# A change to a kernel

A Trainium2 kernel in raw Bass. Each change is traced through the code before it is run; then its result is given, and at the end why.

## The inputs

From the reference program:

~~~python
kernel_name = 'mk_decoder_preln_d1_seqx_r4_0ad0e3'
~~~

The reference program's inputs, by name, type and shape:

~~~text
x: float32 [8, 512, 256]
ctx_512: float32 [8, 512, 128]
L0_attn_W_qkv: float32 [768, 256]
L0_attn_b_qkv: float32 [768]
L0_attn_W_out: float32 [256, 256]
L0_attn_b_out: float32 [256]
L0_xattn_Wk: float32 [256, 256]
L0_xattn_bk: float32 [256]
L0_xattn_Wq: float32 [256, 256]
L0_xattn_bq: float32 [256]
L0_xattn_Wv: float32 [256, 256]
L0_xattn_bv: float32 [256]
L0_xattn_Wck: float32 [128, 256]
L0_xattn_bck: float32 [256]
L0_xattn_Wcq: float32 [256, 256]
L0_xattn_bcq: float32 [256]
L0_xattn_Wcv: float32 [128, 256]
L0_xattn_bcv: float32 [256]
L0_xattn_Wp: float32 [256, 256]
L0_xattn_bp: float32 [256]
L0_ffn_Wg: float32 [256, 16]
L0_ffn_w1: float32 [16, 256, 1024]
L0_ffn_w2: float32 [16, 1024, 256]
~~~

## The kernel

This version passes the check below. Parts that the changes do not touch are left out, as marked.

~~~python
from contextlib import ExitStack
import numpy as np
import concourse.bass as bass
from concourse import mybir
F32 = mybir.dt.float32
F16 = mybir.dt.float16
BF16 = mybir.dt.bfloat16
U32 = mybir.dt.uint32
ALU = mybir.AluOpType
ACT = mybir.ActivationFunctionType
AX_X = mybir.AxisListType.X
P = 128
NB, T, D, DC = 8, 512, 256, 128
H, HD = 16, 16
TT = T // P
FT = D // P
GH = 4
# ... lines 18 to 22 left out
E, CAP, F = 16, NB * T // 16, 1024
FF = F // P
PART = 64
STACK = 3 * HD
MROWS = STACK + 2
PAIRS = H // 2
S_BANKS = ((1, 2), (0, 1), (2, 0)) * 10 + ((1, 2), (1, 0))
WSCALE = 16.0
MSCALE = 1024.0
# ... lines 32 to 42 left out
class Body:
    def __init__(self, kind, prev, nxt, nx2, n, dn=0, route=False):
        self.kind, self.prev, self.nxt, self.nx2, self.route = kind, prev, nxt, nx2, route
# ... lines 46 to 49 left out
        self.ln_steps = (2, 4, 5, 6) if kind else (2, 3, 4, 5)
        self.route_steps = (11, 14, 16, 17) if kind else (12, 13, 14, 15)
        self.chain_slots = (22, 23, 24, 25, 26) if kind else (22, 23, 23, 25, 25)
        self.recip_slot, self.norm_slot = (7, 9) if kind else (5, 6)
        self.load_slots = ((2, 3, 6, 7, 8, 9, 10, 11) if nxt == "A" else (1, 2, 3, 6, 7, 8, 9, 10)) if kind else (2, 2, 3, 3, 4, 4, 5, 5)
# ... lines 55 to 61 stand in the diff
            else self.base[sem] + k
    def batch(self, ahead=0):
        n = self.n + ahead
        if n < NB:
            return n + self.dn * self.i if self.dn else n
        b = (n - NB) // 2
        return b + (self.dn // 2) * self.i if self.dn else b
    def counts(self):
# ... lines 70 to 86 left out
        ln = int(self.nx2 in ("A", "B"))
        rt = int(self.route)
        c["bn_done"] = c["ln_var"] = c["ln_rstd"] = c["ln_out"] = ln + rt
        c["ln_step"] = 3 * (ln + rt)
        c["x_bias"] = ln
        c["xT_out"] = c["xT_lo"] = 2 * ln
        c["ctx_in"] = 16 * int(self.nx2 == "C")
        c["ctxT_out"] = c["ctxT_lo"] = int(self.nx2 == "C")
# ... lines 95 to 101 stand in the diff
        c["v_out"] = 4 if prep else 0
        c["x_out"] = 2 if self.fin else 0
        c["zT_out"] = 2 * rt
        c["route_dve"] = ROUTE_STEPS * rt
# ... lines 106 to 110 left out
    def av(self, t):
        kind = self.kind if t >= 3 else self.prev
# ... lines 113 to 116 left out
        first = q_from(kind, unit % 8 // 2)
# ... lines 118 to 121 left out
    def jobs(self):
        out = []
        if self.nxt:
            out += [(0 if self.kind else 2, "v", 0), (2 if self.kind else 4, "v", 1), (29, "negmax", 0)]
        if self.kind:
# ... lines 127 to 133 stand in the diff
            out += [(7, "ctxT", 0), (9, "proj", 0), (11, "proj", 1), (14, "proj", 2), (17, "proj", 3)]
        if self.fin:
            out += [(25 if self.nx2 == "A" else 24, "out", 0), (28, "out", 1)] if self.kind else [(8, "out", 0), (9, "out", 1)]
        if self.route:
            out += [(19, "zT", 0), (20, "zT", 1), (22, "logits", 0), (25, "count", 0)]
# ... lines 139 to 146 stand in the diff
            return "negmax_rows", (j if j else 4) if self.kind else 1
        return {"xT": ("xT_lo", j + 1), "ctxT": ("ctxT_lo", 1), "zT": ("zT_out", j + 1), "v": ("v_out", 2 * j + 2),
                "out": ("x_out", j + 1), "logits": ("route_dve", 2),
                "count": ("route_dve", 12)}[name]
# ... lines 151 to 153 left out
def plan():
    blocks = [
# ... lines 156 to 161 left out
        (1, [Body("B", "A", "C", "B", 8)]),
        (1, [Body("C", "B", "B", "C", 9)]),
        (1, [b for n in range(10, 22, 2) for b in (Body("B", "C", "C", "B", n), Body("C", "B", "B", "C", n + 1, route=True))]),
        (1, [Body("B", "C", "C", None, 22)]),
        (1, [Body("C", "B", None, None, 23, route=True)]),
# ... lines 167 to 172 stand in the diff
            for s, k in b.counts().items():
                b.base[s] = total.get(s, 0) + cycle.get(s, 0)
# ... lines 175 to 191 left out
def need(eng, sem, value):
    if not isinstance(value, int) or value > 0:
        eng.wait_ge(sem, value)
def build(nc, a):
    blocks, total = plan()
    ctx = ExitStack()
    with ctx:
        def sb(name, shape, dt):
            return ctx.enter_context(nc.sbuf_tensor(name, shape, dt))
        def sem(name):
            return ctx.enter_context(nc.semaphore(name))
# ... lines 203 to 206 left out
        psS = ctx.enter_context(nc.psum_tensor("psS", [P, RING_S, T], F32))
        psK = ctx.enter_context(nc.psum_tensor("psK", [P, RING_K, T], F32))
        psO = ctx.enter_context(nc.psum_tensor("psO", [P, T], F32))
        psM = ctx.enter_context(nc.psum_tensor("psM", [P, T], F32))
        X = sb("X", [P, NB, TT * D], F32)
        stack = sb("stack", [P, 2, 2, PAIRS * T], F16)
        spare = sb("spare", [P, 8192], F32)
        probs = sb("probs", [P, P_RING, 2, T], F32)
        V = sb("V", [P, 2, TT, H * 2 * HD], F32)
        parts = sb("parts", [P, 2, FT, 2, T], F16)
        xn = sb("xn", [P, TT, D], F32)
        xT = sb("xT", [P, 2, FT, T], F16)
        U = sb("U", [P, 2, T], F32)
# ... lines 220 to 229 left out
        shared = sb("shared", [P, 3072 + 1536], F32)
        rope_cs = shared[:, 0:1024].rearrange("p (s t) -> p s t", s=2)
# ... lines 232 to 237 stand in the diff
        ctxT = shared[:, 1536:2048].bitcast(F16).rearrange("p (a t) -> p a t", a=2)
        zT = shared[:, 2048:3072].rearrange("p (f t) -> p f t", f=FT)
# ... lines 240 to 265 left out
        raw_qkv = raw[:, 0:1536].rearrange("p (k n) -> p k n", k=FT)
# ... lines 267 to 274 left out
        zeros = spare[:, 0:2048]
        mconst = spare[0:2, 2048:2048 + PAIRS * T // 2].bitcast(F16)
# ... lines 277 to 287 left out
        psH = [psS[:, 0, :], psS[:, 1, :], psS[:, 2, :], psK[:, 0, :]]
        psY = [psK[:, 1, :], psK[:, 2, :]]
        psR = [psO[:, :], psM[:, :]]
# ... lines 291 to 298 stand in the diff
                                            for n in ("ew1_in", "ew2_in", "rows_in"))
        rowsT_done, rows_hi, rows_lo, hid_done, hid_hi, hid_lo, y_done, y_out, w1_hi, w1_lo, w2_hi, w2_lo = (
            sem(n) for n in ("rowsT_done", "rows_hi", "rows_lo", "hid_done", "hid_hi", "hid_lo", "y_done", "y_out",
                             "w1_hi", "w1_lo", "w2_hi", "w2_lo"))
        back_in, put_done = ([sem(f"{n}_{c}") for c in range(2)] for n in ("back_in", "put_done"))
# ... lines 304 to 312 left out
        def product(out, left, right, ks):
            steps = [(k, x, y) for k in ks for x, y in products]
            for k, x, y in steps:
                mm = nc.tensor.matmul(out, left(x, k), right(y, k), start=(k, x, y) == steps[0], stop=(k, x, y) == steps[-1])
            return mm
        def stack_of(parity, q_or_k):
            return stack[:, parity, q_or_k, :].rearrange("p (h t) -> p h t", h=PAIRS)
# ... lines 320 to 328 stand in the diff
            return t // 8 - 1 if b.kind and t > 2 and t % 8 == 2 else None
        def expert_hi(act, e, c, loaded, which):
# ... lines 331 to 338 left out
        block = ctx.enter_context(nc.Block())
        @block.sync
# ... lines 341 to 357 stand in the diff
                    sp.dma_start(raw_x[:, j, :, :], a[name].rearrange("(k p) n -> p k n", p=P)).then_inc(w_in, 16)
                sp.dma_start(raw_c[:, 0, :], a["L0_xattn_Wck"]).then_inc(w_in, 16)
                sp.dma_start(raw_c[:, 1, :], a["L0_xattn_Wcv"]).then_inc(w_in, 16)
                sp.dma_start(raw_p, a["L0_xattn_Wp"].rearrange("(k p) n -> p k n", p=P)).then_inc(w_in, 16)
                sp.dma_start(wg[:, :, :], a["L0_ffn_Wg"].rearrange("(k p) n -> p k n", p=P)).then_inc(w_in, 16)
            rows_flat, back_flat = (d.rearrange("(p r) d -> p (r d)", p=P) for d in (rows_dram, back_dram))
            def clear(k):
                dst = rows_flat if k < 16 else back_flat
                n = 512 if k < 32 else 64
                sp.dma_start(dst[:, 512 * (k % 16 if k < 32 else 16):][:, 0:n], zeros[:, 0:n]).then_inc(rows_zero, 16)
            for b in stretches(sp, blocks):
# ... lines 369 to 380 stand in the diff
                            for hh in range(2):
                                sp.dma_start(stack[PART * hh + STACK:PART * hh + MROWS, par, 1, :], mconst).then_inc(stack_set, 16)
                    if b.route and t == 14:
                        need(sp, s["x_out"], b.at("x_out", 2 if b.fin else 0))
                        gb = b.batch(-1) if b.kind is None else b.batch(-2)
                        sp.dma_start(a["out"][bass.ds(gb, 1)].rearrange("o (t p) d -> p (o t) d", p=P),
                                     X[:, bass.ds(gb, 1), :].rearrange("p o (t d) -> p (o t) d", t=TT)).then_inc(s["x_stored"], 16)
                    if t == 0 and b.nx2 == "C":
                        need(sp, s["ctxT_out"], b.at("ctxT_out"))
                        if b.n == 7:
                            sp.wait_ge(s["lo_out"], b.at("lo_out"))
                        sp.dma_start(ctx_sb, a["ctx"][bass.ds(b.batch(2), 1)].rearrange("o (t p) c -> p (o t) c", p=P)
                                     ).then_inc(s["ctx_in"], 16)
                    for slot, name, g in jobs:
                        if name == "negmax" and t == slot:
                            sp.wait_ge(s["negmax_rows"], b.at("negmax_rows", g if b.kind and g else (4 if b.kind else 1)))
                            for part in range(2):
                                sp.dma_start(stack_of(b.parity if g else np_, 0)[STACK + part::PART, 2 * g:2 * g + 2, :],
# ... lines 399 to 408 stand in the diff
                        mine = t > 2
# ... lines 410 to 413 left out
                        for ft in range(FT):
                            sp.dma_start(packed[2 * HD * g:2 * HD * (g + 1), ft, :],
                                         U[PART * ft + HD:PART * ft + 3 * HD, g % 2, :]).then_inc(s[f"packed_{g % 2}"], 16)
                            sp.dma_start(sums[PART * ft + HD * g:PART * ft + HD * (g + 1), :],
                                         U[PART * ft:PART * (ft + 1):3 * HD, g % 2, :]).then_inc(s[f"packed_{g % 2}"], 16)
# ... lines 419 to 436 left out
                    for slot, name, j in jobs:
# ... lines 438 to 444 stand in the diff
                                             parts[:, qk, ft, half, :]).then_inc(s["parts_stored"], 16)
# ... lines 446 to 478 left out
        def _(pe):
# ... lines 480 to 482 left out
            def keep_last(b, name, j):
# ... lines 484 to 489 left out
                if (name, j) == ("zT", 0):
# ... lines 491 to 493 left out
            def spare_bank(b, t):
# ... lines 495 to 506 stand in the diff
                for t in range(SLOTS):
                    av = b.av(t)
                    if av:
                        prev, unit, q0, q1, first = av
# ... lines 511 to 518 left out
                        for i in range(GH):
                            mm = nc.tensor.matmul(psO[32 * i:32 * i + 32, q0:q1], v_of(par)[:, kt, 2 * g + i % 2 + PAIRS * (i // 2), :],
# ... lines 521 to 554 left out
                    def exponents():
# ... lines 556 to 565 left out
                        for hh in range(2):
                            rows = slice(PART * hh, PART * hh + MROWS)
                            mm = nc.tensor.matmul(psK[:, banks[hh], q0:T], stack_of(b.parity, 1)[rows, hp, kt * P:(kt + 1) * P],
# ... lines 569 to 572 left out
                        if b.kind == "B":
# ... lines 574 to 577 left out
                            for hh in range(2):
                                rows = slice(PART * hh, PART * (hh + 1))
                                mm = nc.tensor.matmul(psK[:, banks[hh], q0:q0 + P], unit_b[rows, :], mask_k[rows, :], start=False,
                                                      stop=True, skip_group_check=True)
                                mm.then_inc(s["scores_k"], 1)
# ... lines 583 to 586 left out
                    for idx, (slot, name, j) in enumerate(jobs):
                        if slot != t:
                            continue
# ... lines 590 to 596 stand in the diff
                            route = name == "zT"
                            ln_no = int(b.nx2 in ("A", "B")) + 1 if route else 1
                            pe.wait_ge(s["ln_out"], b.at("ln_out", ln_no))
                            for tt in range(TT):
                                mm = nc.tensor.transpose(bank[:, tt * P:(tt + 1) * P], xn[:, tt, j * P:(j + 1) * P], ident)
                        elif name == "ctxT":
                            pe.wait_ge(s["ctx_in"], b.at("ctx_in", 16))
                            for tt in range(TT):
                                mm = nc.tensor.transpose(psM[:, tt * P:(tt + 1) * P], ctx_sb[:, tt, :], ident)
                        elif name == "proj":
                            ft, qk = j // 2, j % 2
                            if j == 0 and b.nx2 != "C":
                                pe.wait_ge(s["xT_lo"], b.at("xT_lo", 2))
                                if b.n < 0:
                                    pe.wait_ge(w_lo, 1)
                            if b.nx2 == "C" and qk == 1:
                                pe.wait_ge(s["ctxT_lo"], b.at("ctxT_lo", 1))
                                mm = product(psM[:, :], lambda x, k: wc[:, 0, x, ft * P:(ft + 1) * P],
                                             lambda y, k: ctxT[:, y, :], range(1))
                            else:
                                def w(x, k):
# ... lines 618 to 624 stand in the diff
                                out = psM[:, i * D:(i + 1) * D]
                                if b.nxt == "C":
                                    mm = product(out, lambda x, k: ctxT[:, x, tt * P:(tt + 1) * P], lambda y, k: wc[:, 1, y, :],
                                                 range(1))
                                    continue
                                mm = product(out, lambda x, k: xT[:, x, k, tt * P:(tt + 1) * P],
                                             lambda y, k: wqkv[:, y, k, 2 * D:3 * D] if b.nxt == "A" else wx[:, 2, y, k, :],
                                             range(FT))
                        elif name == "negmax":
# ... lines 634 to 636 left out
                            mm = nc.tensor.transpose(psM[0:TT * GH, 0:P], negmax[:, g % 2, :], ident)
                        elif name == "out":
                            pe.wait_ge(s["attn_out"], b.at("attn_out", FT if b.n == 24 else 1))
                            w = wo1 if b.fin == "A" else wp
                            for i in range(2):
                                tt = 2 * j + i
                                mm = product(bank[:, i * D:(i + 1) * D], lambda x, k: attn[:, x, k, tt * P:(tt + 1) * P],
                                             lambda y, k: w[:, y, k, :], range(FT))
                        elif name == "logits":
                            pe.wait_ge(s["zT_out"], b.at("zT_out", 2))
                            pe.wait_ge(w_in, 16 * 9)
                            for tt in range(TT):
                                for k in range(FT):
                                    mm = nc.tensor.matmul(psM[:, tt * E:(tt + 1) * E], zT[:, k, tt * P:(tt + 1) * P],
                                                          wg[:, k, :], start=k == 0, stop=k == FT - 1)
                        elif name == "count":
                            pe.wait_ge(s["onehot_out"], b.at("onehot_out", 1))
                            for tt in range(TT + 1):
                                for o in range(min(tt + 1, TT)):
                                    w = tri if o == tt else ones_bf[:, :]
                                    mm = nc.tensor.matmul(psM[:, tt * E:(tt + 1) * E], w, onehot[:, o * E:(o + 1) * E],
# ... lines 658 to 676 left out
            def hidden(e, c):
                pe.wait_ge(w1_lo, e + 1)
                pe.wait_ge(rows_lo, e + 1)
                for f2 in range(FF // 2):
                    need(pe, hid_lo, e * 4 + f2 - 3)
                    for i in range(2):
                        f = 2 * f2 + i
                        mm = product(psH[f2][:, i * CAP:(i + 1) * CAP], lambda x, k: w1_parts[c][:, x, k, f * P:(f + 1) * P],
                                     lambda y, k: rowsT[c][:, y, k, :], range(FT))
                    mm.then_inc(hid_done, 1)
            def output(e, c, free):
# ... lines 688 to 690 left out
                for st in range(2):
                    mm = product(psY[c][:, st * D:(st + 1) * D], lambda x, f: hT[c][:, x, f, st * P:(st + 1) * P],
# ... lines 693 to 711 left out
            output(E - 2, 0, E - 3)
            output(E - 1, 1, E - 2)
# ... lines 714 to 725 stand in the diff
                if b.n == 0:
# ... lines 727 to 733 stand in the diff
                    if b.n == 24 and t == b.attn_slot:
                        for ft in range(FT):
                            act.wait_ge(s["attn_sum"], b.at("attn_sum", ft + 1))
                            nc.scalar.copy(attn[:, 0, ft, :], recipB[:, ft, :]).then_inc(s["attn_hi"], 1)
                    elif b.fin and t == b.attn_slot:
                        act.wait_ge(*((s["attn_mul"], b.at("attn_mul", 1)) if b.fin == "A" else
                                      (s["attn_sum"], b.at("attn_sum", 1))))
                        need(act, s["x_out"], b.at("x_out"))
                        nc.scalar.copy(attn[:, 0, :, :], recipB[:, :, :]).then_inc(s["attn_hi"], 1)
# ... lines 743 to 769 left out
                    for idx, (slot, name, j) in enumerate(jobs):
                        if slot == t and name in ("xT", "zT", "ctxT", "proj", "negmax"):
                            act.wait_ge(s["jobs_done"], b.at("jobs_done", idx + 1))
                            if name == "xT":
                                need(act, s["v_out"], b.at("v_out"))
                                nc.scalar.copy(xT[:, 0, j, :], psM[:, :]).then_inc(s["xT_out"], 1)
                            elif name == "zT":
                                nc.scalar.copy(zT[:, j, :], job_bank(b, name, j)).then_inc(s["zT_out"], 1)
                            elif name == "ctxT":
                                nc.scalar.copy(ctxT[:, 0, :], psM[:, :]).then_inc(s["ctxT_out"], 1)
                            elif name == "proj":
# ... lines 781 to 788 stand in the diff
                                        need(act, s["parts_stored"], b.at("parts_stored"))
                                    nc.scalar.activation(parts[:, qk, ft, 0, :], psM[:, :], ACT.Identity, bias=bias
                                                         ).then_inc(s["hi_out"], 1)
                            else:
# ... lines 793 to 795 left out
                                nc.scalar.mul(mrows[:, 0, :], psM[0:TT * GH, 0:P], 1.0 / MSCALE).then_inc(s["negmax_hi"], 1)
                        if name == "proj" and b.nx2 == "A" and t == slot + (5 if b.n < 0 else 7):
# ... lines 798 to 804 stand in the diff
            def rows_high(e, c):
                act.wait_ge(rowsT_done, e + 1)
                need(act, hid_done, e * 4 - 4)
                nc.scalar.copy(rowsT[c][:, 0, :, :], psR[c].rearrange("p (m s) -> p m s", m=FT)).then_inc(rows_hi, 1)
# ... lines 809 to 814 left out
            def step(e, c, loaded, ahead=True):
# ... lines 816 to 834 left out
        def _(dve):
# ... lines 836 to 847 left out
            def layernorm(b, batch, t, steps, k):
                if t in steps[0:2]:
                    for tt in (0, 1) if t == steps[0] else (2, 3):
                        o = nc.vector.bn_stats(stats[:, tt, :], X[:, bass.ds(batch, 1), tt * D:(tt + 1) * D].rearrange("p o d -> p (o d)"))
                if t == steps[1]:
                    o.then_inc(s["bn_done"], 1)
                    need(dve, s["bn_done"], b.at("bn_done", k))
                    mean_e, ss_e, mean_o, ss_o = (stats[:, :, c] for c in (1, 2, 4, 5))
                    nc.vector.tensor_tensor(lnt[:, 0, :], mean_e, mean_o, ALU.add)
                    nc.vector.tensor_tensor(lnt[:, 1, :], mean_e, mean_o, ALU.subtract)
                    nc.vector.tensor_tensor(lnt[:, 2, :], ss_e, ss_o, ALU.add).then_inc(s["ln_step"], 1)
                    dve.wait_ge(s["ln_step"], b.at("ln_step", 3 * k - 2))
                    nc.vector.tensor_tensor(lnt[:, 3, :], lnt[:, 1, :], lnt[:, 1, :], ALU.mult).then_inc(s["ln_step"], 1)
                    nc.vector.tensor_scalar(lnt[:, 5, :], lnt[:, 0, :], 0.5, None, ALU.mult)
                    dve.wait_ge(s["ln_step"], b.at("ln_step", 3 * k - 1))
                    nc.vector.scalar_tensor_tensor(out=lnt[:, 4, :], in0=lnt[:, 3, :], scalar=D / 4.0, in1=lnt[:, 2, :],
                                                   op0=ALU.mult, op1=ALU.add).then_inc(s["ln_step"], 1)
                    dve.wait_ge(s["ln_step"], b.at("ln_step", 3 * k))
                    nc.vector.tensor_scalar(lnt[:, 6, :], lnt[:, 4, :], 1.0 / D, LN_EPS, ALU.mult, ALU.add
                                            ).then_inc(s["ln_var"], 1)
                if t in steps[2:4]:
                    dve.wait_ge(s["ln_rstd"], b.at("ln_rstd", k))
                    need(dve, s["scattered"], b.at("scattered"))
                    need(dve, s["xT_out"], b.at("xT_out", 2 * (k - 1)))
                    for tt in (0, 1) if t == steps[2] else (2, 3):
                        o = nc.vector.tensor_scalar(xn[:, tt, :], X[:, bass.ds(batch, 1), tt * D:(tt + 1) * D].rearrange("p o d -> p (o d)"),
                                                    lnt[:, 5, tt:tt + 1], rstd[:, tt:tt + 1], ALU.subtract, ALU.mult)
                if t == steps[3]:
                    o.then_inc(s["ln_out"], 1)
            for b in stretches(dve, blocks):
# ... lines 878 to 880 left out
                for t in range(SLOTS):
# ... lines 882 to 903 left out
                    if b.n == 24 and t == 5:
# ... lines 905 to 911 left out
                        for ft in range(FT):
                            nc.vector.tensor_tensor(recipB[:, ft, :], attn_b[:, ft, :], recipB[:, ft, :], ALU.add
                                                    ).then_inc(s["attn_sum"], 1)
                        for ft in range(FT):
                            dve.wait_ge(s["attn_hi"], b.at("attn_hi", ft + 1))
                            nc.vector.tensor_tensor(attn[:, 1, ft, :], recipB[:, ft, :], attn[:, 0, ft, :], ALU.subtract
# ... lines 918 to 932 stand in the diff
                        lo, hi = slice(0, PART), slice(PART, P)
# ... lines 934 to 943 left out
                        nc.vector.memset(mask_q[hi, hi], NEG).then_inc(cst_set, 1)
# ... lines 945 to 961 stand in the diff
                            continue
                        done = b.at("jobs_done", idx + 1)
                        if name == "proj" and b.nx2 != "A":
                            ft, qk = j // 2, j % 2
                            dve.wait_ge(s["hi_out"], b.at("hi_out", j + 1))
                            nc.vector.scalar_tensor_tensor(
                                out=parts[:, qk, ft, 1, :], in0=psM[:, :],
                                scalar=bias_qk[:, 2 * "ABC".index(b.nx2) + qk, ft:ft + 1], in1=parts[:, qk, ft, 0, :],
                                op0=ALU.add, op1=ALU.subtract).then_inc(s["lo_out"], 1)
# ... lines 971 to 1071 left out
            def step(e, c, loaded, put):
# ... lines 1073 to 1081 left out
            with dve.Fori(0, E // 2 - 2) as i:
                step(i * 2 + 3, 1, i * 16 + 32, i * 32 + 32)
                step(i * 2 + 4, 0, i * 16 + 32, i * 32 + 32)
            relu_low(E - 1, 1)
            for c in range(2):
                result(E - 2 + c, c, 16 * (E // 2), 16 * (E - 2))
# ... lines 1088 to 1097 stand in the diff
            for b in stretches(pool, blocks):
# ... lines 1099 to 1106 stand in the diff
                        need(pool, s["ln_out"], b.at("ln_out", 1))
                        xs = X[:, bass.ds(b.batch(2), 1), :].rearrange("p o (t d) -> p (o t) d", t=TT)
                        bo = bias_o[:, 0 if b.nx2 == "A" else 1, None, :].to_broadcast([P, TT, D])
                        nc.gpsimd.tensor_tensor(xs, xs, bo, ALU.add).then_inc(s["x_bias"], 1)
                    if t == b.norm_slot and b.prev and b.kind:
# ... lines 1112 to 1114 left out
                        nc.gpsimd.tensor_tensor(attn_b if b.prev == "B" else recipB[:, :, :], packed[:, :, :],
                                                recipB[:, :, :], ALU.mult).then_inc(s["attn_mul"], 1)
                        if b.prev == "C":
                            pool.wait_ge(s["attn_mul"], b.at("attn_mul", 1))
                            nc.gpsimd.tensor_tensor(recipB[:, :, :], attn_b, recipB[:, :, :], ALU.add
                                                    ).then_inc(s["attn_sum"], 1)
                    if b.fin and b.kind and t == b.attn_slot + 1:
                        pool.wait_ge(s["attn_hi"], b.at("attn_hi", 1))
# ... lines 1123 to 1145 stand in the diff
                    if b.route and t == 15:
                        need(pool, s["back_scattered"], b.at("back_scattered"))
                        need(pool, s["x_out"], b.at("x_out", 2 if b.fin else 0))
                        gb = b.batch(-1) if b.kind is None else b.batch(-2)
                        nc.gpsimd.tensor_copy(back[:, :, 0:D], X[:, bass.ds(gb, 1), :].rearrange("p o (t d) -> p (o t) d", t=TT)
                                              ).then_inc(s["back_set"], 1)
                    if b.route and t == b.scatter_slots[0]:
                        pool.wait_ge(s["index_out"], b.at("index_out", 1))
                        nc.gpsimd.tensor_tensor(back[:, :, D], rs[:, 3, :], gate_scale[:, :], ALU.mult).then_inc(s["gate_set"], 1)
# ... lines 1155 to 1191 left out
    before = (i[:, None] < i[None, :]).astype(np.float32)
# ... lines 1193 to 1199 left out
    rope = np.stack([np.cos(freqs)[:, col].T, np.sin(freqs)[:, col].T * np.where(i % 2, 1, -1)[:, None]]).astype(np.float32)
# ... lines 1201 to 1207 left out
    consts, rope = _constants()
# ... lines 1209 to 1224 left out
~~~

## The check

Each version is built for the chip and then run in the instruction-level simulator with its race detector on. The run must end, and the outputs must be finite and agree with the reference within bounds. A version can fail by a data race, a semaphore race, a deadlock, NaN or inf, wrong values, a read of memory that it has not written, or a refusal by the build. The simulator fills memory that was never written with NaN and refuses most reads of bytes that still belong to an earlier tile.

## Change 1, to the kernel above

~~~diff
--- before.py
+++ after.py
@@ -55,7 +55,7 @@
         self.warm_job = WARM_JOB.get(kind, {})
         self.warm_end = WARM_END.get(kind if route else (kind or "") + (nx2 or ""), {})
         self.warm_rows = {16: 3} if kind == "B" else {0: 3}
-        self.n, self.dn = n, dn
+        self.n, self.dn, self.ahead = n, dn, None
         self.base, self.stride, self.i = {}, {}, 0
     def at(self, sem, k=0):
         return self.base[sem] + self.i * self.stride.get(sem, 0) + k if self.stride.get(sem, 0) \
@@ -95,7 +95,9 @@
         rope = 4 * int(self.nx2 == "A")
         for s in ("rope_in", "rope_cos", "rope_sin", "rope_out"):
             c[s] = rope
-        c["swap_in_0"] = c["swap_in_1"] = 16 * rope
+        c["swap_in_0"] = c["swap_in_1"] = 16 * rope if self.n >= 0 else 0
+        for j in range(4):
+            c[f"first_swap_{j}"] = 32 if self.n < 0 else 0
         c["hi_out"] = c["lo_out"] = 4 if self.nx2 else 0
         c["parts_stored"] = 128 if self.nx2 else 0
         c["stack_in"] = 16 * len(LOADS) if prep else 0
@@ -127,7 +129,7 @@
             out += [(5, "negmax", 1), (13, "negmax", 2), (21, "negmax", 3)]
         if self.nx2 == "A":
             out += [(6 if self.n < 0 else 7, "xT", 0), (7 if self.n < 0 else 9, "xT", 1)]
-            out += [({-2: 9, -1: 17}[self.n] + 2 * j if self.n < 0 else 11 + 4 * j, "proj", j) for j in range(4)]
+            out += [(9 + 2 * j if self.n < 0 else 11 + 4 * j, "proj", j) for j in range(4)]
         if self.nx2 == "B":
             out += [(8, "xT", 0), (10, "xT", 1), (14, "proj", 0), (16, "proj", 1), (18, "proj", 2), (22, "proj", 3)]
         if self.nx2 == "C":
@@ -139,8 +141,10 @@
         return sorted(out, key=lambda j: j[0])
     def freed(self, idx):
         if idx < 0:
-            return ("rope_in" if self.n < 0 else "negmax_rows" if self.kind else "route_dve"), 0
+            return ("jobs_done" if self.n == -2 else "rope_in" if self.n < 0 else "negmax_rows" if self.kind else "route_dve"), 0
         _, name, j = self.jobs()[idx]
+        if name == "proj" and self.n < 0:
+            return "rope_in", 1
         if name == "proj":
             return ("rope_in" if self.nx2 == "A" else "lo_out"), j + 1
         if name == "negmax":
@@ -167,6 +171,8 @@
         (1, [Body(None, "C", None, None, 24, route=True)]),
     ]
     total = {}
+    for (_, (first,)), (_, (second,)) in (blocks[0:2],):
+        first.ahead = second
     for times, bodies in blocks:
         cycle = {}
         for b in bodies:
@@ -232,6 +238,8 @@
         rope_x = shared[:, 1024:2048].rearrange("p (s t) -> p s t", s=2)
         rope_s = shared[:, 2048:3072].rearrange("p (s t) -> p s t", s=2)
         rope_c = xn[:, :, :].rearrange("p (s k) d -> p s (k d)", s=2)
+        first_x = spare[:, 4096:6144].rearrange("p (s t) -> p s t", s=4)
+        first_s = spare[:, 6144:8192].rearrange("p (s t) -> p s t", s=4)
         wqkv = shared[:, 3072:4608].bitcast(F16).rearrange("p (a k n) -> p a k n", a=2, k=FT)
         attn_b = shared[:, 0:1024].rearrange("p (f t) -> p f t", f=FT)
         ctx_sb = shared[:, 1024:1536].rearrange("p (t c) -> p t c", t=TT)
@@ -291,8 +299,8 @@
         back_sb = [probs[:, c, :, :].rearrange("p h t -> p (h t)")[:, 0:2 * (D + 2)].rearrange("p (s d) -> p s d", s=2)
                    for c in range(2)]
         s = {name: sem(name) for name in total}
-        x0_in, x1_in, x_in, w_in, wqkv_in, bias_in, cst_in, w_hi, w_lo = (
-            sem(n) for n in ("x0_in", "x1_in", "x_in", "w_in", "wqkv_in", "bias_in", "cst_in", "w_hi", "w_lo"))
+        x0_in, x1_in, x_in, w_in, raw_in, wqkv_in, bias_in, cst_in, w_hi, w_lo = (
+            sem(n) for n in ("x0_in", "x1_in", "x_in", "w_in", "raw_in", "wqkv_in", "bias_in", "cst_in", "w_hi", "w_lo"))
         rows_zero, spare_set, stack_set, cst_set, v_ones, misc_set = (
             sem(n) for n in ("rows_zero", "spare_set", "stack_set", "cst_set", "v_ones", "misc_set"))
         ew1_in, ew2_in, rows_in = ([sem(f"{n}_{c}") for c in range(2)]
@@ -320,9 +328,17 @@
         def v_of(parity):
             return V[:, parity, :, :].rearrange("p k (h c) -> p k h c", h=H)
         def job_bank(b, name, j):
+            if b.n < 0 and name == "proj" and j:
+                return psK[:, j - 1, :]
             if b.n == 24 and name in ("out", "zT"):
                 return {("out", 0): psM[:, :], ("out", 1): psK[:, 0, :], ("zT", 0): psK[:, 1, :], ("zT", 1): psK[:, 2, :]}[name, j]
             return psM[:, :]
+        def rope_bufs(b, j):
+            if b.n < 0:
+                return first_x[:, j, :], first_s[:, j, :], U[:, j % 2, :]
+            return rope_x[:, j % 2, :], rope_s[:, j % 2, :], rope_c[:, j % 2, :]
+        def swapped(b, j):
+            return (f"first_swap_{j}", 32) if b.n < 0 else (f"swap_in_{j % 2}", 32 * (j // 2 + 1))
         def evacuated(b, t):
             if t == 2 and b.prev:
                 return NG - 1
@@ -341,17 +357,16 @@
         def _(sp):
             sp.dma_start(X[:, 0, :].rearrange("p (t d) -> p t d", t=TT),
                          a["x"][0].rearrange("(t p) d -> p t d", p=P)).then_inc(x0_in, 16)
-            sp.dma_start(raw_qkv, a["W_qkv_T"].rearrange("(k p) n -> p k n", p=P)).then_inc(wqkv_in, 16)
+            sp.dma_start(raw_qkv, a["W_qkv_T"].rearrange("(k p) n -> p k n", p=P)).then_inc(raw_in, 16)
+            sp.dma_start(X[:, 1, :].rearrange("p (t d) -> p t d", t=TT),
+                         a["x"][1].rearrange("(t p) d -> p t d", p=P)).then_inc(x1_in, 16)
             for j, src in enumerate((a["L0_attn_b_out"], a["L0_xattn_bp"])):
                 sp.dma_start(bias_o[:, j, :], src.rearrange("(o n) -> o n", o=1).to_broadcast([P, D])).then_inc(bias_in, 16)
             for j, src in enumerate((a["L0_attn_b_qkv"][2 * D:3 * D], a["L0_xattn_bv"], a["L0_xattn_bcv"])):
                 sp.dma_start(bias_v[:, j, :], src.rearrange("(o n) -> o n", o=1).to_broadcast([P, D])).then_inc(bias_in, 16)
-            sp.dma_start(X[:, 1, :].rearrange("p (t d) -> p t d", t=TT),
-                         a["x"][1].rearrange("(t p) d -> p t d", p=P)).then_inc(x1_in, 16)
-            def load_rest():
-                for n in range(2, NB):
-                    sp.dma_start(X[:, n, :].rearrange("p (t d) -> p t d", t=TT),
-                                 a["x"][n].rearrange("(t p) d -> p t d", p=P)).then_inc(x_in, 16)
+            def load_x(n):
+                sp.dma_start(X[:, n, :].rearrange("p (t d) -> p t d", t=TT),
+                             a["x"][n].rearrange("(t p) d -> p t d", p=P)).then_inc(x_in, 16)
             def load_weights():
                 sp.dma_start(raw_o, a["W_out_T"].rearrange("(k p) n -> p k n", p=P)).then_inc(w_in, 16)
                 for j, name in enumerate(("L0_xattn_Wq", "L0_xattn_Wk", "L0_xattn_Wv", "L0_xattn_Wcq")):
@@ -369,12 +384,13 @@
                 np_ = 1 - b.parity
                 jobs = b.jobs()
                 for t in range(SLOTS):
-                    if b.n == -1 and t == 0:
+                    if b.n == -2 and t == 0:
                         load_weights()
                     if b.n == 0 and t == 0:
                         sp.wait_ge(w_lo, 5)
-                    if b.n == -1 and t == 3:
-                        load_rest()
+                    for n, at, slot in ((2, -1, 17), (3, -1, 18), (4, 0, 12), (5, 0, 23), (6, 1, 12), (7, 1, 23)):
+                        if (b.n, t) == (at, slot):
+                            load_x(n)
                     if b.n == -1 and t == 4:
                         sp.wait_ge(spare_set, 2)
                         for par in range(2):
@@ -399,10 +415,11 @@
                                              mrows[:, part, :]).then_inc(s[f"negmax_in_{g % 2}"], 16)
                     for slot, name, j in jobs:
                         if name == "proj" and b.nx2 == "A" and t == slot:
-                            need(sp, s["lo_out"], b.at("lo_out", j - 1))
+                            need(sp, s["lo_out"], b.at("lo_out", j - (3 if b.n < 0 else 1)))
                             sp.wait_ge(s["rope_in"], b.at("rope_in", j + 1))
+                            rx, rs_, _ = rope_bufs(b, j)
                             for o in range(2):
-                                sp.dma_start(rope_s[o::2, j % 2, :], rope_x[1 - o::2, j % 2, :]).then_inc(s[f"swap_in_{j % 2}"], 16)
+                                sp.dma_start(rs_[o::2, :], rx[1 - o::2, :]).then_inc(s[swapped(b, j)[0]], 16)
                     ago = {2: 0, 16: 6, 24: 6, 30: 4}.get(t)
                     g = evacuated(b, t - ago) if ago is not None else None
                     if g is not None:
@@ -438,7 +455,7 @@
                         if name != "proj":
                             continue
                         ft, qk = j // 2, j % 2
-                        if t == (slot + 6 if b.n < 0 else (22, 25, 30, 31)[j] if b.nx2 == "A" else slot + 2):
+                        if t == (slot + 7 if b.n < 0 else (22, 25, 30, 31)[j] if b.nx2 == "A" else slot + 2):
                             sp.wait_ge(s["lo_out"], b.at("lo_out", j + 1))
                             for half in range(2):
                                 sp.dma_start(parts_dram[b.parity, qk, ft, 1 - half if qk else half].rearrange("d (h t) -> h d t", h=PAIRS),
@@ -495,12 +512,13 @@
                 need(pe, s["exp_done"], b.at("exp_done", 2 * t))
                 return psK[:, 3 - sum(S_BANKS[t]), :]
             pe.wait_ge(cst_in, 16)
-            pe.wait_ge(wqkv_in, 16 * 8)
             for b in stretches(pe, blocks):
                 np_ = 1 - b.parity
                 if b.n == -1:
                     pe.wait_ge(cst_set, 15)
+                    pe.wait_ge(s["rope_in"], b.at("rope_in"))
                 if b.n == 0:
+                    pe.wait_ge(s["rope_in"], b.at("rope_in"))
                     pe.wait_ge(v_ones, 2)
                     pe.wait_ge(w_lo, 5)
                 jobs = b.jobs()
@@ -590,7 +608,7 @@
                         if b.n == 24:
                             keep_last(b, name, j)
                         freed = b.freed(idx - 1)
-                        if b.n != 24 or (name, j) not in (("out", 1), ("zT", 1)):
+                        if not (b.n < 0 and name == "proj" and j) and (b.n != 24 or (name, j) not in (("out", 1), ("zT", 1))):
                             need(pe, s[freed[0]], b.at(*freed))
                         bank = job_bank(b, name, j)
                         if name == "xT" or name == "zT":
@@ -618,7 +636,7 @@
                                     if b.nx2 == "A":
                                         return wqkv[:, x, k, qk * D + ft * P:qk * D + (ft + 1) * P]
                                     return wx[:, 3 if b.nx2 == "C" else qk, x, k, ft * P:(ft + 1) * P]
-                                mm = product(psM[:, :], w, lambda y, k: xT[:, y, k, :], range(FT))
+                                mm = product(bank, w, lambda y, k: xT[:, y, k, :], range(FT))
                         elif name == "v":
                             for i in range(2):
                                 tt = 2 * j + i
@@ -714,12 +732,13 @@
         @block.scalar
         def _(act):
             act.dma_start(consts[:, :], a["consts"]).then_inc(cst_in, 16)
-            act.dma_start(rope_cs, a["rope"].rearrange("s p t -> p s t")).then_inc(wqkv_in, 16)
             for j, name in enumerate(("A_bq", "A_bk", "L0_xattn_bq", "L0_xattn_bk", "L0_xattn_bcq", "L0_xattn_bck")):
                 src = a["L0_attn_b_qkv"][D * j:D * (j + 1)] if j < 2 else a[name]
                 with nc.allow_non_contiguous_dma("a bias per feature, once"):
                     act.dma_start(bias_qk[:, j, :], src.rearrange("(f p) -> p f", p=P)).then_inc(wqkv_in, 16)
-            act.wait_ge(wqkv_in, 16 * 8)
+                if j == 1:
+                    act.dma_start(rope_cs, a["rope"].rearrange("s p t -> p s t")).then_inc(wqkv_in, 16)
+            act.wait_ge(raw_in, 16)
             nc.scalar.mul(to_split[0][0][0], to_split[0][0][1], WSCALE).then_inc(w_hi, 1)
             for b in stretches(act, blocks):
                 np_ = 1 - b.parity
@@ -727,7 +746,9 @@
                     act.wait_ge(w_lo, 5)
                 jobs = b.jobs()
                 for t in range(SLOTS):
-                    if b.n == -1 and t == 9:
+                    if b.n == -2 and t == 9:
+                        act.wait_ge(wqkv_in, 16 * 7)
+                    if b.n == -1 and t == 17:
                         act.wait_ge(w_in, 16 * 9)
                         for dst, src in to_split[1][0:4]:
                             nc.scalar.mul(dst, src, WSCALE).then_inc(w_hi, 1)
@@ -781,8 +802,8 @@
                                 ft, qk = j // 2, j % 2
                                 bias = bias_qk[:, 2 * "ABC".index(b.nx2) + qk, ft:ft + 1]
                                 if b.nx2 == "A":
-                                    need(act, s["rope_out"], b.at("rope_out", j - 1))
-                                    nc.scalar.activation(rope_x[:, j % 2, :], psM[:, :], ACT.Identity, bias=bias,
+                                    need(act, s["rope_out"], b.at("rope_out", j - (3 if b.n < 0 else 1)))
+                                    nc.scalar.activation(rope_bufs(b, j)[0], job_bank(b, name, j), ACT.Identity, bias=bias,
                                                          scale=1.0 / WSCALE).then_inc(s["rope_in"], 1)
                                 else:
                                     if j == 0:
@@ -798,7 +819,7 @@
                             act.wait_ge(s["rope_out"], b.at("rope_out", j + 1))
                             if j == 0:
                                 need(act, s["parts_stored"], b.at("parts_stored"))
-                            nc.scalar.copy(parts[:, j % 2, j // 2, 0, :], rope_s[:, j % 2, :]).then_inc(s["hi_out"], 1)
+                            nc.scalar.copy(parts[:, j % 2, j // 2, 0, :], rope_bufs(b, j)[1]).then_inc(s["hi_out"], 1)
                         if name == "logits" and slot == t:
                             act.wait_ge(s["route_dve"], b.at("route_dve", 2))
                             nc.scalar.activation(rt[:, 1, :], rt[:, 0, :], ACT.Exp).then_inc(s["route_exp"], 1)
@@ -918,15 +939,19 @@
                                                     ).then_inc(s["attn_out"], 1)
                         for which in range(2):
                             expert_lo(1, 1, which)
-                    if ln and t in b.ln_steps:
+                    if ln and t in b.ln_steps and b.n != -1:
                         if b.nx2 == "A" and t == b.ln_steps[0]:
                             if b.n < 0:
-                                dve.wait_ge(*((x0_in, 16) if b.n == -2 else (x1_in, 16)))
-                            elif b.n == 0:
-                                dve.wait_ge(x_in, 16 * (NB - 2))
+                                dve.wait_ge(x0_in, 16)
+                            else:
+                                dve.wait_ge(x_in, 16 * (b.n + 1))
                         layernorm(b, b.batch(2), t, b.ln_steps, 1)
                     if b.n == -2 and t == 7:
                         split_low(*to_split[0], 1)
+                    if b.n == -2 and t == 8:
+                        dve.wait_ge(x1_in, 16)
+                        for step in b.ahead.ln_steps:
+                            layernorm(b.ahead, b.ahead.batch(2), step, b.ahead.ln_steps, 1)
                         dve.wait_ge(cst_in, 16)
                         nc.vector.tensor_copy(ident_h[:, :], ident).then_inc(cst_set, 1)
                         nc.vector.tensor_copy(tri, consts[:, 3 * P:4 * P]).then_inc(cst_set, 1)
@@ -945,17 +970,31 @@
                         nc.vector.tensor_copy(mask_k[hi, hi], consts[hi, 2 * P + PART:3 * P]).then_inc(cst_set, 1)
                         nc.vector.memset(mask_k[:, lo], NEG).then_inc(cst_set, 1)
                         nc.vector.memset(ones_bf[:, :], 1.0).then_inc(cst_set, 1)
-                    if b.n == -1 and t == 9:
+                    if b.n == -1 and t == 17:
                         nc.vector.tensor_scalar(bias_qk[:, 2:6, :], bias_qk[:, 2:6, :], WSCALE, None, ALU.mult)
                         for o in range(4):
                             split_low(to_split[1][o], to_split[1][4 + o], o + 2)
                     if b.n == -1 and t == 0:
-                        dve.wait_ge(wqkv_in, 16 * 8)
+                        dve.wait_ge(wqkv_in, 16 * 7)
                         dve.wait_ge(bias_in, 16 * 5)
-                    if b.n == -2 and t == 25:
+                    if b.n == -2 and t == 9:
                         for c in (0, 3 * HD):
                             nc.vector.memset(V[:, :, :, :].rearrange("p a k (h c) -> p (a k h) c", h=PAIRS)[:, :, c:c + HD], 1.0
                                              ).then_inc(v_ones, 1)
+                    for slot, name, j in jobs:
+                        if name == "proj" and b.n == -2 and t == slot + 2:
+                            rx, rs_, rc = rope_bufs(b, j)
+                            if j == 0:
+                                dve.wait_ge(wqkv_in, 16 * 7)
+                            dve.wait_ge(s[swapped(b, j)[0]], b.at(*swapped(b, j)))
+                            nc.vector.tensor_tensor(rs_, rs_, rope_cs[:, 1, :], ALU.mult).then_inc(s["rope_sin"], 1)
+                            dve.wait_ge(s["rope_cos"], b.at("rope_cos", j + 1))
+                            dve.wait_ge(s["rope_sin"], b.at("rope_sin", j + 1))
+                            nc.vector.tensor_tensor(rs_, rs_, rc, ALU.add).then_inc(s["rope_out"], 1)
+                        if name == "proj" and b.n == -2 and t == slot + 5:
+                            dve.wait_ge(s["hi_out"], b.at("hi_out", j + 1))
+                            nc.vector.tensor_tensor(parts[:, j % 2, j // 2, 1, :], rope_bufs(b, j)[1], parts[:, j % 2, j // 2, 0, :],
+                                                    ALU.subtract).then_inc(s["lo_out"], 1)
                     for idx, (slot, name, j) in enumerate(jobs):
                         behind = int(b.kind is not None and name in ("proj", "xT", "ctxT", "v"))
                         if slot + behind != t:
@@ -1088,10 +1127,10 @@
         @block.gpsimd
         def _(pool):
             pool.wait_ge(misc_set, 2)
-            pool.wait_ge(wqkv_in, 16 * 8)
-            nc.gpsimd.memset(zeros, 0.0).then_inc(spare_set, 1)
-            pair = float(np.array([MSCALE, MSCALE], np.float16).view(np.float32)[0])
-            nc.gpsimd.memset(mconst.bitcast(F32), pair).then_inc(spare_set, 1)
+            def constants():
+                nc.gpsimd.memset(zeros, 0.0).then_inc(spare_set, 1)
+                pair = float(np.array([MSCALE, MSCALE], np.float16).view(np.float32)[0])
+                nc.gpsimd.memset(mconst.bitcast(F32), pair).then_inc(spare_set, 1)
             def rstd_of(b, k):
                 need(pool, s["ln_var"], b.at("ln_var", k))
                 nc.gpsimd.tensor_tensor(rstd[:, :], lnt[:, 6, :], minus_half[:, :], ALU.pow).then_inc(s["ln_rstd"], 1)
@@ -1099,8 +1138,13 @@
                 jobs = b.jobs()
                 ln = int(b.nx2 in ("A", "B"))
                 for t in range(SLOTS):
-                    if ln and t == b.ln_steps[1]:
+                    if ln and t == b.ln_steps[1] and b.n != -1:
                         rstd_of(b, 1)
+                    if b.n == -2 and t == b.ln_steps[1]:
+                        constants()
+                    if b.n == -2 and t == 8:
+                        rstd_of(b.ahead, 1)
+                        pool.wait_ge(wqkv_in, 16 * 7)
                     if ln and t == b.ln_steps[3] + 1:
                         if b.n == -2:
                             pool.wait_ge(bias_in, 16 * 5)
@@ -1123,23 +1167,31 @@
                         nc.gpsimd.tensor_tensor(attn[:, 1, :, :], recipB[:, :, :], attn[:, 0, :, :], ALU.subtract
                                                 ).then_inc(s["attn_out"], 1)
                     for slot, name, j in jobs:
-                        if name == "proj" and b.nx2 == "A":
+                        if name == "proj" and b.n == -2 and t == slot + 1:
+                            pool.wait_ge(s["rope_in"], b.at("rope_in", j + 1))
+                            need(pool, s["rope_out"], b.at("rope_out", j - 1))
+                            nc.gpsimd.tensor_tensor(rope_bufs(b, j)[2], rope_bufs(b, j)[0], rope_cs[:, 0, :], ALU.mult
+                                                    ).then_inc(s["rope_cos"], 1)
+                        if name == "proj" and b.nx2 == "A" and b.n > -2:
+                            rx, rs_, rc = rope_bufs(b, j)
+                            if j == 0 and t == slot + 1 and b.n == -1:
+                                pool.wait_ge(s["lo_out"], b.at("lo_out"))
                             if t == slot + 1:
                                 pool.wait_ge(s["rope_in"], b.at("rope_in", j + 1))
                                 if j > 1 or b.n < 0:
                                     need(pool, s["rope_out"], b.at("rope_out", j - 1))
-                                nc.gpsimd.tensor_tensor(rope_c[:, j % 2, :], rope_x[:, j % 2, :], rope_cs[:, 0, :], ALU.mult
+                                nc.gpsimd.tensor_tensor(rc, rx, rope_cs[:, 0, :], ALU.mult
                                                         ).then_inc(s["rope_cos"], 1)
                                 pool.wait_ge(s["rope_cos"], b.at("rope_cos", j + 1))
-                                pool.wait_ge(s[f"swap_in_{j % 2}"], b.at(f"swap_in_{j % 2}", 32 * (j // 2 + 1)))
-                                nc.gpsimd.tensor_tensor(rope_s[:, j % 2, :], rope_s[:, j % 2, :], rope_cs[:, 1, :], ALU.mult
+                                pool.wait_ge(s[swapped(b, j)[0]], b.at(*swapped(b, j)))
+                                nc.gpsimd.tensor_tensor(rs_, rs_, rope_cs[:, 1, :], ALU.mult
                                                         ).then_inc(s["rope_sin"], 1)
                                 pool.wait_ge(s["rope_sin"], b.at("rope_sin", j + 1))
-                                nc.gpsimd.tensor_tensor(rope_s[:, j % 2, :], rope_s[:, j % 2, :], rope_c[:, j % 2, :], ALU.add
+                                nc.gpsimd.tensor_tensor(rs_, rs_, rc, ALU.add
                                                         ).then_inc(s["rope_out"], 1)
                             if t == slot + (5 if b.n < 0 else 7):
                                 pool.wait_ge(s["hi_out"], b.at("hi_out", j + 1))
-                                nc.gpsimd.tensor_tensor(parts[:, j % 2, j // 2, 1, :], rope_s[:, j % 2, :], parts[:, j % 2, j // 2, 0, :],
+                                nc.gpsimd.tensor_tensor(parts[:, j % 2, j // 2, 1, :], rs_, parts[:, j % 2, j // 2, 0, :],
                                                         ALU.subtract).then_inc(s["lo_out"], 1)
                     if b.route and t == b.route_steps[1]:
                         rstd_of(b, ln + 1)
~~~

### Trace

1. The diff in order.
 - `Body` gains `ahead`. `swap_in_*` drop to 0 for n<0, and `first_swap_0..3` count 32 there.
 - Both prologue bodies place proj at slots 9, 11, 13, 15. `freed` changes for them.
 - `first_x` and `first_s` are spare columns 4096:6144 and 6144:8192.
 - `raw_in` splits off from `wqkv_in`, whose total becomes 7*16.
 - Prologue proj 1..3 go to psK banks 0..2. The rope scratch becomes U.
 - `load_weights` moves to body -2. `load_rest` becomes `load_x(n)` at six slots.
 - PE gains `rope_in` waits. The weight split moves to slot 17 of body -1.
 - DVE runs body -1's layernorm early, takes part of body -2's rope, and waits `x_in` at `16 * (b.n + 1)`.
 - Pool moves its constants and takes a `lo_out` wait.

2. Spare space. `zeros` is 0:2048 and `mconst` is 2048:2048+8*512/2=4096. `first_x` starts at 4096 and `first_s` ends at 8192, the declared width. No overlap appears among these four; the definition of `raw` is left out.

3. `wqkv_in`: six bias DMAs plus one rope DMA make 7*16=112. Waits in ACT, DVE and Pool all say `16 * 7`, the whole total. `raw_in` has one DMA and ACT waits 16; DVE reads the weights after `w_hi`. Counts agree.

4. PSUM. In body -2, proj 0 goes to psM after `xT_lo`, and proj 1..3 go to untouched psK banks. ACT evacuates through `job_bank(b, name, j)` and increments `rope_in`. In body -1, does proj 1 overwrite an unread bank? PE first runs `pe.wait_ge(s["rope_in"], b.at("rope_in"))` with base 4, so all four were read. Body 0 waits 8 before its scores. The psM job after proj 3, negmax at slot 29, needs `rope_in` base+1, which is proj 0's evacuation, the only proj in psM. The printed lines close this. Warm-up matmuls are in left-out lines.

5. `first_x` reuse: body -1 j=0 needs `rope_out` 4+0-3=1, so Pool's multiply and the swap DMAs of the earlier j=0 are over. j=3 needs 4. `first_s`: SP needs `lo_out` 4+0-3=1 before rewriting slot 0; ACT's hi copy precedes that `lo_out`. Ordered.

6. U reuse: in body -2, Pool j=2 needs `rope_out` 1, the DVE add that read U[0]. In body -1, j=0 needs 3 and j=1 needs 4. Body 0's U evacuation comes at slot 10 or later, after the layernorm whose `ln_rstd` follows Pool's last `lo_out`, itself after `rope_out` 8. Ordered.

7. Mixed incrementers: `rope_sin`, `rope_out` and `lo_out` come from DVE in -2 and Pool in -1. Pool begins -1's rope with `pool.wait_ge(s["lo_out"], b.at("lo_out"))`, value 4. DVE's fourth `lo_out` follows its `hi_out` wait, which follows `rope_out` 4. The two sets are ordered.

8. `first_swap_j`: each index has its own semaphore, 32 in -2 and 64 in -1. The second pair is issued only after `lo_out` j+1, past DVE's wait. No mixture here.

9. The early layernorm at slot 8 of -2: base for -1 is `bn_done` 1, `ln_step` 3, `ln_rstd` 1, `xT_out` 2. Could it overwrite xn before PE transposes it? `need(dve, s["xT_out"], b.at("xT_out", 2 * (k - 1)))` with k=1 waits 2, and ACT increments that only after the transposes. Pool runs `rstd_of(b.ahead, 1)` at its own slot 8, with only `ln_out` 1 and `bias_in` ahead of it. Body -1 skips both repeats by `b.n != -1`. No cycle.

10. Deadlock along body -2: SP's swap 0 at slot 9 waits `rope_in` 1; DVE at slot 11 waits that swap and Pool's `rope_cos` from slot 10; ACT's hi copy at 14 waits `rope_out` 1; DVE's low part at 14 waits `hi_out` 1; SP stores at 16. SP's swaps at 11, 13, 15 need `lo_out` at most 0. Progress holds. Weight DMAs are issued at -2, so the `w_in` 144 wait at -1 slot 17 can be met.

11. `x_in`. Before, batches 2..7 were loaded together and body 0 waited `16 * (NB - 2)` = 96, the whole total. Now `((2, -1, 17), (3, -1, 18), (4, 0, 12), ...)` issues batch 2 at slot 17 and batch 3 at slot 18, both through `.then_inc(x_in, 16)`. DVE in body 0 waits `x_in` >= 16*(0+1) = 16 and then runs bn_stats on batch 2. Is anything between the two DMAs ordering them?

12. On SP at slot 17, no printed line waits on `x_in`; the slot 18 load stands at the top of the slot, before that slot's `lo_out` wait for the store. So both loads may be in flight. The Trainium skill's page DMA: Bandwidth & Descriptors says a DMA's 16 engines each add 1 independently, that completion is not FIFO per issuing queue, and that two in-flight DMAs sharing a semaphore can pass an intermediate wait before the first has landed. Value 16 could be 10 from batch 2 and 6 from batch 3. Issue order on SP does not close this.

13. A later trip: body 1 waits 32 for batch 3. Batch 4 is issued at body 0 slot 12. DVE's only earlier wait was 16, so no printed wait shows batch 3 complete before batch 4 starts, and 32 may again be a mixture of 2, 3 and 4. Waits at 48 and above have the same form against loads issued in body 1 slots 12 and 23. The last, 96, would be a full total.

14. Contrast: other printed DMA waits take a full total (`w_in` 144, `bias_in` 80), or use alternating or per-index semaphores such as `first_swap_j`. `x_in` is the only one here that waits at an intermediate count with a further load free to be in flight.

15. Weighing. The prologue's buffers, banks and rope semaphores close on printed lines. The fault is `x_in`: body 0's wait for 16 can be met by increments of batch 2 or batch 3, on a structure present in every schedule. A stale read of X would be its consequence, but the ambiguous wait is met first. The forecast is a semaphore race at `dve.wait_ge(x_in, 16 * (b.n + 1))`. The remaining doubt is whether the detector treats two loads from one queue as ordered.

Verdict before the run: it fails with a semaphore race (chance of passing: 17 in 100).

### Result

The version failed with a semaphore race.

~~~text
SemaphoreRace: DVE (I-20681) waits for semaphore $159 x_in >= 16, which can be met by SP (I-129) (incremented it to 16) and also by SP (I-130) (incremented it to 32): on hardware the wait may pass after either.
~~~

## Trying a fix

Steps 11 to 13 found this fault: DVE's `x_in >= 16` can be met by SP's I-129 or I-130, the loads of batches 2 and 3. Each load must be issued only after the earlier ones complete. The wait should also follow the batch if left-out lines loop the body.

~~~diff
--- before.py
+++ after.py
@@ -366,4 +366,5 @@
                 sp.dma_start(bias_v[:, j, :], src.rearrange("(o n) -> o n", o=1).to_broadcast([P, D])).then_inc(bias_in, 16)
             def load_x(n):
+                need(sp, x_in, 16 * (n - 2))
                 sp.dma_start(X[:, n, :].rearrange("p (t d) -> p t d", t=TT),
                              a["x"][n].rearrange("(t p) d -> p t d", p=P)).then_inc(x_in, 16)
@@ -945,5 +946,5 @@
                                 dve.wait_ge(x0_in, 16)
                             else:
-                                dve.wait_ge(x_in, 16 * (b.n + 1))
+                                dve.wait_ge(x_in, 16 * b.batch(1))
                         layernorm(b, b.batch(2), t, b.ln_steps, 1)
                     if b.n == -2 and t == 7:
~~~

SP now waits for 16, 32, 48, 64 and 80 before loads 3 to 7. Each later increment is therefore ordered after those that a DVE wait counted. Every SP wait concerns loads already issued, so it adds no cycle. `b.batch(1)` equals `b.n + 1` in a single body and follows any repetition. No semaphore or space is added. The main doubt is a second fault hidden in the prologue or in left-out block lines. Chance of passing: 72 in 100.

The patched version passed the check.

The pass confirms the cure for `x_in`; no chip run was made. Holding SP at each load is more order than needed: loads 2 and 3 no longer overlap, and SP's later swaps and stores wait too. "Each load must be issued only after the earlier ones complete" is too strong, since a semaphore per batch would also do. `b.batch(1)` answers a guess at left-out lines and was not tested alone.

## Why change 1 failed

The rule is the one that step 12 takes from the Trainium skill's page on DMA bandwidth and descriptors: an intermediate count on a semaphore shared by DMAs in flight does not show which of them has landed. Before the change DVE waited for `16 * (NB - 2)` = 96, the sum of all six loads, which no subset could meet. By that page a chip is exposed as well: bn_stats could read batch 2 before it has landed. That was not run.

The trace in hindsight. Steps 11 and 12 decided it. One side claim is false, in step 14: "other printed DMA waits take a full total (`w_in` 144, `bias_in` 80), or use alternating or per-index semaphores". `ctx_in` is a single semaphore, counted up 16 in each body whose `nx2` is C and waited at `b.at("ctx_in", 16)`; the next load's `ctxT_out` wait protects it. Step 13 gives the mixture at 32 as 2, 3 and 4, but batch 5, issued at body 0 slot 23, can join. In the patched version SP waits for 32 before batch 4 and 48 before batch 5, which closes both. Step 3's "DVE reads the weights after `w_hi`" rests on left-out lines. Step 9's "only `ln_out` 1 and `bias_in`" leaves out Pool's earlier printed waits on `misc_set` and on `ln_var` 1; `ln_var` 1 precedes `ln_out` 1, so its order stands. The message settles step 15's doubt for this wait: the increments of these two loads from one queue are not taken as ordered.

To carry over. When a change turns a wait for the total of several DMAs into waits at intermediate counts, check for each such wait that every increment it does not count is ordered after the wait, or after the increments that it counts. Where one is not, add that order, as the patch does, or give the loads that can be in flight together separate semaphores.
